# A change to a kernel

A Trainium2 kernel in Tile for eight cores. Each change is traced through the code before it is run; then its result is given, and at the end why.

## The inputs

From the reference program:

~~~python
kernel_name = 'mk_adaln_d1_jaxref_r8_4649f5'
~~~

The reference program's inputs, by name, type and shape, before any split over the cores:

~~~text
L0_attn_x: bfloat16 [4, 512, 256]
L0_attn_attn_norm_w: bfloat16 [256]
L0_attn_ffn_norm_w: bfloat16 [256]
L0_attn_w_qkv: bfloat16 [768, 256]
L0_attn_w_o: bfloat16 [256, 256]
L0_attn_w_up: bfloat16 [1024, 256]
L0_attn_w_down: bfloat16 [256, 512]
L0_ffn_Wg: bfloat16 [704, 256]
L0_ffn_Wu: bfloat16 [704, 256]
L0_ffn_Wd: bfloat16 [256, 704]
L0_ffn_Wr: bfloat16 [8, 256]
L0_ffn_Ag: bfloat16 [8, 16, 256]
L0_ffn_Bg: bfloat16 [8, 704, 16]
L0_ffn_Au: bfloat16 [8, 16, 256]
L0_ffn_Bu: bfloat16 [8, 704, 16]
L0_ffn_Ad: bfloat16 [8, 16, 704]
L0_ffn_Bd: bfloat16 [8, 256, 16]
L0_c: bfloat16 [4, 256]
L0_wmod: bfloat16 [256, 1536]
~~~

## The kernel

This version passes the check below.

~~~python
import ml_dtypes
import numpy as np
from concourse import mybir
from concourse.bass import MemoryType
BF = mybir.dt.bfloat16
F32 = mybir.dt.float32
F16 = mybir.dt.float16
ALU = mybir.AluOpType
ACT = mybir.ActivationFunctionType
AX = mybir.AxisListType
NEG = -1.0e30
EPS = 1e-5
def input_shard_spec():
    return {
        "L0_attn_x": (("core_a", "core_b"), "hbm", None),
        "L0_c": (("core_a", "core_b"), None),
    }
def _consts():
    p = np.arange(128)
    ident = np.eye(128)
    p32 = np.arange(32)
    tri = np.where(p32[None, :] > (p % 32)[:, None], NEG, 0.0)
    i32 = (p32[None, :] == (p % 32)[:, None]) * 1.0
    ones = np.ones((128, 128))
    lm = [np.where(p[None, :] > (p % 32)[:, None] + 32 * ch, NEG, 0.0) for ch in range(4)]
    half = (p // 4) % 2
    inv = 1.0 / 10000.0 ** ((p % 4) * 2 / 8.0)
    ang = inv[:, None] * p[None, :]
    cos = np.cos(ang)
    sin = np.sin(ang) * np.where(half == 1, 1.0, -1.0)[:, None]
    pm = ((p[:, None] // 8) % 4 == np.arange(4)[None, :]).astype(np.float64)
    iota = np.tile(np.repeat(np.arange(8.0), 16), (128, 1))
    bfc = np.concatenate([ident, tri, i32, ones] + lm, 1).astype(ml_dtypes.bfloat16)
    f32c = np.concatenate([cos, sin, pm, iota], 1).astype(np.float32)
    return bfc, f32c
def kernel(tc, ins, outs):
    nc = tc.nc
    V, S, G, T = nc.vector, nc.scalar, nc.gpsimd, nc.tensor
    out = outs[0]
    bfc, f32c = _consts()
    cb_d = nc.inline_tensor(bfc, name="cbf")
    cf_d = nc.inline_tensor(f32c, name="cf32")
    with (
        tc.sbuf_pool(name="w", bufs=1) as W,
        tc.sbuf_pool(name="a", bufs=1) as A,
        tc.sbuf_pool(name="r", bufs=3) as R,
        tc.psum_pool(name="ps", bufs=2) as P,
        nc.allow_non_contiguous_dma(reason="small loads"),
    ):
        def wt(name, shape, dt=BF):
            return W.tile(shape, dt, name=name)
        def at(name, shape, dt=BF):
            return A.tile(shape, dt, name=name)
        def bank(dt=F32):
            return P.tile([128, 512 if dt == F32 else 1024], dt, name="mm", bufs=4)
        def bank2():
            return P.tile([128, 2, 512], F32, name="s", bufs=2)
        D = nc.sync.dma_start
        cT = wt("cT", [128, 2])
        D(out=cT[:], in_=ins["L0_c"][:, :].rearrange("o (k p) -> p (o k)", p=128))
        x_sb = wt("x_sb", [128, 2, 256])
        nc.scalar.dma_start(out=x_sb[:], in_=ins["L0_attn_x"][:, :, :].rearrange("o (b p) d -> p (o b) d", p=128))
        wmod = wt("wmod", [128, 2, 1536])
        wsrc = ins["L0_wmod"][:, :].rearrange("(k p) n -> p k n", p=128)
        D(out=wmod[:, :, 0:512], in_=wsrc[:, :, 0:512])
        cbf = wt("cbf", [128, 832])
        D(out=cbf[:, 0:128], in_=cb_d[:, 0:128])
        nw = wt("nw", [128, 4])
        D(out=nw[:, 0:2], in_=ins["L0_attn_attn_norm_w"][:].rearrange("(k p) -> p k", p=128))
        D(out=nw[:, 2:4], in_=ins["L0_attn_ffn_norm_w"][:].rearrange("(k p) -> p k", p=128))
        def load(name, key, shape, pat, **kw):
            t = wt(name, shape)
            D(out=t[:], in_=ins[key][:, :].rearrange(pat, **kw))
            return t
        qkv_n = load("qkv_n", "L0_attn_w_qkv", [128, 6, 256], "(c p) h -> p c h", p=128)
        cf = wt("cf", [128, 388], F32)
        D(out=cf[:], in_=cf_d[:, :])
        D(out=cbf[:, 128:832], in_=cb_d[:, 128:832])
        D(out=wmod[:, :, 512:1536], in_=wsrc[:, :, 512:1536])
        wo_n = load("wo_n", "L0_attn_w_o", [128, 2, 256], "(c p) h -> p c h", p=128)
        up_n = load("up_n", "L0_attn_w_up", [128, 8, 256], "(c p) h -> p c h", p=128)
        dn_n = load("dn_n", "L0_attn_w_down", [128, 2, 512], "(c p) h -> p c h", p=128)
        wr_n = wt("wr_n", [8, 256])
        D(out=wr_n[:], in_=ins["L0_ffn_Wr"][:, :])
        ag_n = wt("ag_n", [128, 256])
        D(out=ag_n[:], in_=ins["L0_ffn_Ag"][:, :, :].rearrange("e r d -> (e r) d"))
        au_n = wt("au_n", [128, 256])
        D(out=au_n[:], in_=ins["L0_ffn_Au"][:, :, :].rearrange("e r d -> (e r) d"))
        def load704(name, key):
            t = wt(name, [128, 6, 256])
            D(out=t[:, 0:5, :], in_=ins[key][0:640, :].rearrange("(c p) h -> p c h", p=128))
            D(out=t[0:64, 5, :], in_=ins[key][640:704, :])
            return t
        wg_n = load704("wg_n", "L0_ffn_Wg")
        wu_n = load704("wu_n", "L0_ffn_Wu")
        def loadB(name, key):
            t = wt(name, [128, 6, 8, 16])
            for c in range(6):
                n = 128 if c < 5 else 64
                D(out=t[0:n, c], in_=ins[key][:, c * 128:c * 128 + n, :].rearrange("e f r -> f e r"))
            return t
        bg_n = loadB("bg_n", "L0_ffn_Bg")
        bu_n = loadB("bu_n", "L0_ffn_Bu")
        wd_n = load("wd_n", "L0_ffn_Wd", [128, 2, 704], "(c p) h -> p c h", p=128)
        ad_n = wt("ad_n", [128, 704])
        D(out=ad_n[:], in_=ins["L0_ffn_Ad"][:, :, :].rearrange("e r d -> (e r) d"))
        bd_n = wt("bd_n", [128, 2, 8, 16])
        for c in range(2):
            D(out=bd_n[:, c], in_=ins["L0_ffn_Bd"][:, c * 128:c * 128 + 128, :].rearrange("e f r -> f e r"))
        ident, tri, i32, ones = cbf[:, 0:128], cbf[:, 128:160], cbf[:, 160:192], cbf[:, 192:320]
        cosT, sinT, pm, iota = cf[:, 0:128], cf[:, 128:256], cf[:, 256:260], cf[:, 260:388]
        mhalf = wt("mhalf", [128, 1], F32)
        G.memset(mhalf[:], -0.5)
        def rstd(dst, var):
            t = R.tile([128, 1], F32, name="ve")
            V.tensor_scalar(t[:], var, EPS, None, ALU.add)
            G.tensor_tensor(dst, t[:], mhalf[:], ALU.pow)
        def mean_rstd(src, nm):
            st = R.tile([128, 6], F32, name="st")
            V.bn_stats(st[:], src)
            mv = R.tile([128, 2], F32, name="mv" + nm)
            V.bn_aggr(mv[:], st[:])
            rs = R.tile([128, 1], F32, name="rs" + nm)
            rstd(rs[:], mv[:, 1:2])
            return mv, rs
        th = at("th", [128, 2], F32)
        S.activation(th[:], cT[:], ACT.Tanh, scale=0.5)
        sc = at("sc", [128, 2], F32)
        V.tensor_scalar(sc[:], th[:], 1.0, 0.5, ALU.add, ALU.mult)
        V.tensor_tensor(sc[:], sc[:], cT[:], ALU.mult)
        shi = at("shi", [128, 2], F16)
        V.tensor_copy(shi[:], sc[:])
        shb = at("shb", [128, 4, 128], F16)
        for k in range(2):
            V.tensor_copy(shb[:, k], shi[:, k:k + 1].to_broadcast([128, 128]))
        pmod = bank()
        for i in range(2):
            T.matmul(pmod[:], lhsT=shb[:, i], rhs=wmod[:, i, 0:512], start=i == 0, stop=i == 1)
        stats = [mean_rstd(x_sb[:, b], "a") for b in range(2)]
        idh = wt("idh", [128, 128], F16)
        V.tensor_copy(idh[:], ident)
        nwf = wt("nwf", [128, 4], F32)
        G.tensor_copy(nwf[:], nw[:])
        ca1 = at("ca1", [128, 256], F32)
        V.tensor_scalar(ca1[:], pmod[:, 256:512], 1.0, None, ALU.add)
        flip = [0]
        def trans(dst, srcs, mult=None, pt=None):
            n = sum(s.shape[0] for s in srcs)
            k = srcs[0].shape[1]
            if pt is None:
                pt = bank(BF)
            o = 0
            for s in srcs:
                T.transpose(pt[0:k, o:o + s.shape[0]], s, ident[0:s.shape[0], 0:s.shape[0]])
                o += s.shape[0]
            flip[0] ^= 1
            if mult is not None:
                V.tensor_scalar(dst, pt[0:k, 0:n], mult, None, ALU.mult)
            elif flip[0]:
                S.copy(dst, pt[0:k, 0:n])
            else:
                V.tensor_copy(dst, pt[0:k, 0:n])
        qkvT = at("qkvT", [128, 2, 768])
        for kc in range(2):
            trans(qkvT[:, kc], [qkv_n[:, c, kc * 128:kc * 128 + 128] for c in range(6)])
        rotT = at("rotT", [128, 2, 512])
        for kc in range(2):
            a = qkvT[:, kc, 0:512].rearrange("p (h s d) -> p h s d", s=2, d=4)
            r = rotT[:, kc].rearrange("p (h s d) -> p h s d", s=2, d=4)
            for s in range(2):
                G.tensor_copy(r[:, :, s], a[:, :, 1 - s])
        def rms(dst, src):
            jk = R.tile([128, 256], F32, name="jk")
            ss = R.tile([128, 1], F32, name="ss")
            S.activation(jk[:], src, ACT.Square, scale=1.0 / 16, accum_out=ss[:])
            rs = R.tile([128, 1], F32, name="rsq")
            rstd(rs[:], ss[:])
            V.tensor_scalar(dst, src, rs[:], None, ALU.mult)
        def to_feature(dst, ts, src, scale, bias=None):
            pt = bank(F16)
            for kc in range(2):
                T.transpose(pt[:, kc * 128:kc * 128 + 128], src[:, kc * 128:kc * 128 + 128], idh[:])
            if bias is None:
                V.tensor_scalar(dst[:, 0, ts], pt[:, 0:128], scale[:, 0:1], None, ALU.mult)
                S.activation(dst[:, 1, ts], pt[:, 128:256], ACT.Copy, scale=scale[:, 1:2])
            else:
                V.tensor_scalar(dst[:, 0, ts], pt[:, 0:128], scale[:, 0:1], bias[:, 0:1], ALU.mult, ALU.add)
                S.activation(dst[:, 1, ts], pt[:, 128:256], ACT.Identity, scale=scale[:, 1:2], bias=bias[:, 1:2])
        TS = [slice(0, 128), slice(128, 256)]
        h = at("h", [128, 2, 256], F32)
        hT = at("hT", [128, 2, 256], F16)
        for b in range(2):
            mv, rs = stats[b]
            xn = R.tile([128, 256], F32, name="xn")
            V.scalar_tensor_tensor(xn[:], x_sb[:, b], mv[:, 0:1], ca1[:], ALU.subtract, ALU.mult)
            V.scalar_tensor_tensor(h[:, b], xn[:], rs[:], pmod[:, 0:256], ALU.mult, ALU.add)
            hn = R.tile([128, 256], F16, name="hn")
            rms(hn[:], h[:, b])
            to_feature(hT, TS[b], hn, nwf[:, 0:2])
        qkT = at("qkT", [128, 4, 256], F16)
        mqk = at("mqk", [128, 4, 2, 4, 128], F16)
        for c in (2, 0, 3, 1):
            pa = bank()
            for w, o in ((qkvT, 0), (rotT, 256)):
                for kc in range(2):
                    T.matmul(pa[:, o:o + 256], lhsT=w[:, kc, c * 128:c * 128 + 128], rhs=hT[:, kc], start=kc == 0, stop=kc == 1)
            t1 = R.tile([128, 2, 128], F32, name="t1")
            V.tensor_tensor(t1[:], pa[:, 0:256].rearrange("p (b t) -> p b t", b=2), cosT.unsqueeze(1).to_broadcast([128, 2, 128]), ALU.mult)
            t2 = R.tile([128, 2, 128], F32, name="t2")
            V.tensor_tensor(t2[:], pa[:, 256:512].rearrange("p (b t) -> p b t", b=2), sinT.unsqueeze(1).to_broadcast([128, 2, 128]), ALU.mult)
            E = V if c >= 2 else G
            E.tensor_tensor(qkT[:, c], t1[:].rearrange("p b t -> p (b t)"), t2[:].rearrange("p b t -> p (b t)"), ALU.add)
            q3 = qkT[:, c].rearrange("p (b t) -> p b t", b=2)
            for j in range(4):
                if c >= 2 and j < 2:
                    V.tensor_scalar(mqk[:, c, :, j], q3, pm[:, j:j + 1], None, ALU.mult)
                elif j >= 2:
                    S.activation(mqk[:, c, :, j], q3, ACT.Copy, scale=pm[:, j:j + 1])
                else:
                    G.tensor_scalar(mqk[:, c, :, j], q3, pm[:, j:j + 1], None, ALU.mult)
        v9 = at("v9", [128, 2, 32, 9], F16)
        G.memset(v9[:], 1.0)
        for b in range(2):
            pv = bank()
            for kc in range(2):
                T.matmul(pv[:, 0:256], lhsT=hT[:, kc, TS[b]], rhs=qkvT[:, kc, 512:768], start=kc == 0, stop=kc == 1)
            S.copy(v9[:, b, :, 0:8], pv[:, 0:256].rearrange("p (h d) -> p h d", d=8))
        GR = [slice(32 * g, 32 * g + 32) for g in range(4)]
        nm = at("nm", [128, 2, 2, 4, 4])
        dg = at("dg", [128, 2, 8, 4, 32])
        def pass1(dst, b, c, ch):
            n = 32 * ch + 32
            for ps in GR:
                T.matmul(dst[ps], lhsT=qkT[ps, c, b * 128 + 32 * ch:b * 128 + 32 * ch + 32], rhs=mqk[ps, 2 + c, b, :, 0:n], start=True, stop=False, skip_group_check=True)
            d4 = dst.rearrange("p (j k) -> p j k", j=4)
            for ps in GR:
                T.matmul(d4[ps, :, n - 32:n], lhsT=ident[ps, ps], rhs=tri[ps].unsqueeze(1).to_broadcast([32, 4, 32]), start=False, stop=True, skip_group_check=True)
        def rmax(dst, src, k):
            V.tensor_reduce(dst, src.rearrange("p (j k) -> p j k", k=k), AX.X, ALU.max, negate=True)
        def maxima(b):
            for c in range(2):
                xa = bank2()
                pass1(xa[:, 0], b, c, 3)
                rmax(nm[:, b, c, :, 3], xa[:, 0], 128)
                pass1(xa[:, 1, 0:384], b, c, 2)
                pass1(xa[:, 1, 384:512], b, c, 0)
                rmax(nm[:, b, c, :, 2], xa[:, 1, 0:384], 96)
                rmax(nm[:, b, c, :, 0], xa[:, 1, 384:512], 32)
            xb = bank()
            for c in range(2):
                pass1(xb[:, 256 * c:256 * c + 256], b, c, 1)
            V.tensor_reduce(nm[:, b, :, :, 1], xb[:].rearrange("p (c j k) -> p c j k", c=2, k=64), AX.X, ALU.max, negate=True)
            V.tensor_tensor(dg[:, b].rearrange("p a h q -> p (a h) q"), nm[:, b].rearrange("p c j h -> p (c j h)").unsqueeze(2).to_broadcast([128, 32, 32]),
                            i32.unsqueeze(1).to_broadcast([128, 32, 32]), ALU.mult)
        pTs = {}
        def probs(b, c, g2):
            if b not in pTs:
                pTs[b] = A.tile([128, 32, 128], F16, name="pT%d" % b)
            pT = pTs[b]
            s2 = bank2()
            for gi in range(2):
                ps = GR[g2 * 2 + gi]
                T.matmul(s2[:, gi], lhsT=ones[ps], rhs=dg[ps, b, 4 * c:4 * c + 4].rearrange("p j h q -> p (j h q)"), start=True, stop=False, skip_group_check=True)
            for ch in range(4):
                for gi in range(2):
                    ps = GR[g2 * 2 + gi]
                    T.matmul(s2[:, gi].rearrange("p (j h q) -> p j h q", j=4, h=4)[:, :, ch], lhsT=cbf[ps, 320 + 128 * ch:448 + 128 * ch],
                             rhs=i32[ps].unsqueeze(1).to_broadcast([32, 4, 32]), start=False, stop=False, skip_group_check=True)
            for gi in range(2):
                ps = GR[g2 * 2 + gi]
                T.matmul(s2[:, gi], lhsT=qkT[ps, 2 + c, TS[b]], rhs=mqk[ps, c, b], start=False, stop=True, skip_group_check=True)
            h0 = c * 16 + g2 * 8
            S.activation(pT[:, h0:h0 + 8].rearrange("p a k -> p (a k)"), s2[:].rearrange("p a k -> p (a k)"), ACT.Exp, scale=8 ** -0.5)
        ctxT = at("ctxT", [128, 2, 256], F16)
        woT = at("woT", [128, 2, 256])
        upT = at("upT", [128, 2, 1024])
        dnT = at("dnT", [128, 4, 256])
        x2 = at("x2", [128, 2, 256], F32)
        x2T = at("x2T", [128, 2, 256], F16)
        def context(b):
            pT = pTs[b]
            cx = bank()
            for hh in range(32):
                T.matmul(cx[:, hh * 9:hh * 9 + 9], lhsT=pT[:, hh], rhs=v9[:, b, hh], start=True, stop=True)
            cx3 = cx[:, 0:288].rearrange("p (h d) -> p h d", d=9)
            rc = R.tile([128, 32, 1], F32, name="rc")
            V.reciprocal(rc[:], cx3[:, :, 8:9])
            cn = R.tile([128, 256], F16, name="cn")
            V.tensor_tensor(cn[:].rearrange("p (h d) -> p h d", d=8), cx3[:, :, 0:8], rc[:].to_broadcast([128, 32, 8]), ALU.mult)
            pt = bank(F16)
            for kc in range(2):
                T.transpose(pt[:, kc * 128:kc * 128 + 128], cn[:, kc * 128:kc * 128 + 128], idh[:])
            V.tensor_copy(ctxT[:, :, TS[b]], pt[:, 0:256].rearrange("p (k t) -> p k t", k=2))
            po = bank()
            for kc in range(2):
                T.matmul(po[:, 0:256], lhsT=ctxT[:, kc, TS[b]], rhs=woT[:, kc], start=kc == 0, stop=kc == 1)
            V.tensor_tensor(x2[:, b], h[:, b], po[:, 0:256], ALU.add)
            hn = R.tile([128, 256], F16, name="hn")
            rms(hn[:], x2[:, b])
            to_feature(x2T, TS[b], hn, nwf[:, 2:4])
        maxima(0)
        probs(0, 0, 0)
        probs(0, 0, 1)
        maxima(1)
        probs(0, 1, 0)
        probs(0, 1, 1)
        for kc in range(2):
            trans(woT[:, kc], [wo_n[:, c, kc * 128:kc * 128 + 128] for c in range(2)])
        context(0)
        for c in range(2):
            for g2 in range(2):
                probs(1, c, g2)
        context(1)
        V.tensor_tensor(sc[:], sc[:], shi[:], ALU.subtract)
        for k in range(2):
            V.tensor_copy(shb[:, 2 + k], sc[:, k:k + 1].to_broadcast([128, 128]))
        gs = []
        for o in (512, 1280):
            pg = bank()
            for i in range(4):
                T.matmul(pg[:, 0:256], lhsT=shb[:, i], rhs=wmod[:, i % 2, o:o + 256], start=i == 0, stop=i == 3)
            gr = R.tile([128, 256], F32, name="gr")
            S.copy(gr[:], pg[:, 0:256])
            sg = R.tile([128, 256], F32, name="sg")
            G.tensor_scalar(sg[:], gr[:], 0.0, 2.0, ALU.is_ge, ALU.mult)
            G.tensor_scalar(sg[:], sg[:], -1.0, None, ALU.add)
            ab = R.tile([128, 256], F32, name="ab")
            V.scalar_tensor_tensor(ab[:], gr[:], -1.0, gr[:], ALU.mult, ALU.max)
            V.tensor_scalar(ab[:], ab[:], 0.25, None, ALU.max)
            gt = at("gate%d" % o, [128, 256], F32)
            G.tensor_tensor(gt[:], sg[:], ab[:], ALU.mult)
            gs.append(gt)
        ga, gb = gs
        mc = bank()
        for j, n in enumerate((3, 4)):
            for kc in range(2):
                for i in range(2):
                    T.matmul(mc[:, 2 * j + kc:2 * j + kc + 1], lhsT=wmod[:, i, n * 256 + kc * 128:n * 256 + kc * 128 + 128],
                             rhs=shi[:, i:i + 1], start=i == 0, stop=i == 1)
        modc = at("modc", [128, 4], F32)
        V.tensor_copy(modc[:, 0:2], mc[:, 0:2])
        V.tensor_scalar(modc[:, 2:4], mc[:, 2:4], 1.0, None, ALU.add)
        for kc in range(2):
            trans(upT[:, kc], [up_n[:, c, kc * 128:kc * 128 + 128] for c in range(8)])
        trans(dnT[:].rearrange("p a b -> p (a b)"), [dn_n[:, o, f * 128:f * 128 + 128] for f in range(4) for o in range(2)])
        aT = at("aT", [128, 4, 256], F16)
        xg = at("xg", [128, 2, 256], F32)
        x3 = at("x3", [128, 2, 256], F32)
        h2T = at("h2T", [128, 2, 256], F16)
        oh = at("oh", [128, 2, 2, 128])
        ow = at("ow", [128, 2, 2, 128])
        def mlp(b):
            G.tensor_tensor(xg[:, b], x2[:, b], ga[:], ALU.mult)
            G.tensor_tensor(xg[:, b], xg[:, b], x_sb[:, b], ALU.add)
            for f in range(4):
                pg = bank()
                for o, fo in ((0, f), (128, 4 + f)):
                    for kc in range(2):
                        T.matmul(pg[:, o:o + 128], lhsT=upT[:, kc, fo * 128:fo * 128 + 128], rhs=x2T[:, kc, TS[b]], start=kc == 0, stop=kc == 1)
                sg = R.tile([128, 128], F32, name="slu")
                S.activation(sg[:], pg[:, 0:128], ACT.Silu)
                V.scalar_tensor_tensor(aT[:, f, TS[b]], sg[:], 2.0 ** -6, pg[:, 128:256], ALU.mult, ALU.mult)
            pd = bank()
            for f in range(4):
                T.matmul(pd[:, 0:256], lhsT=aT[:, f, TS[b]], rhs=dnT[:, f], start=f == 0, stop=f == 3)
            t = R.tile([128, 256], F32, name="t3")
            V.scalar_tensor_tensor(t[:], pd[:, 0:256], 64.0, ga[:], ALU.mult, ALU.mult)
            V.tensor_tensor(x3[:, b], t[:], xg[:, b], ALU.add)
            mv, rs = mean_rstd(x3[:, b], "b")
            hn = R.tile([128, 256], F16, name="hn")
            V.tensor_scalar(hn[:], x3[:, b], mv[:, 0:1], rs[:], ALU.subtract, ALU.mult)
            to_feature(h2T, TS[b], hn, modc[:, 2:4], modc[:, 0:2])
        zT = at("zT", [128, 2, 2, 128], F16)
        zm = at("zm", [128, 2, 2, 2, 128])
        mw = at("mw", [128, 2, 2, 128])
        def router(b):
            pl = bank()
            for kc in range(2):
                T.matmul(pl[:, 0:8], lhsT=h2T[:, kc, TS[b]], rhs=arT[:, kc, 256:264], start=kc == 0, stop=kc == 1)
            m8 = R.tile([128, 8], F32, name="m8")
            V.max(m8[:], pl[:, 0:8])
            ix = R.tile([128, 8], mybir.dt.uint32, name="ix")
            V.max_index(ix[:], m8[:], pl[:, 0:8])
            ixf = R.tile([128, 8], F32, name="ixf")
            V.tensor_copy(ixf[:], ix[:])
            for k in range(2):
                V.tensor_scalar(oh[:, b, k], iota, ixf[:, k:k + 1], None, ALU.is_equal)
            pz = bank()
            for i in range(2):
                for kc in range(2):
                    T.matmul(pz[:, i * 128:i * 128 + 128], lhsT=arT[:, kc, i * 128:i * 128 + 128], rhs=h2T[:, kc, TS[b]], start=kc == 0, stop=kc == 1)
            S.copy(zT[:, b].rearrange("p a b -> p (a b)"), pz[:, 0:256])
            pm1 = bank()
            for k in range(2):
                T.matmul(pm1[:, k * 128:k * 128 + 128], lhsT=oh[:, b, k], rhs=ident, start=True, stop=True)
            V.tensor_tensor(zm[:, b], pm1[:, 0:256].rearrange("p (k t) -> p k t", k=2).unsqueeze(1).to_broadcast([128, 2, 2, 128]),
                            zT[:, b].unsqueeze(2).to_broadcast([128, 2, 2, 128]), ALU.mult)
            d8 = R.tile([128, 8], F32, name="d8")
            V.tensor_scalar(d8[:], m8[:], m8[:, 0:1], None, ALU.subtract)
            t8 = R.tile([128, 8], F32, name="t8")
            S.activation(t8[:], d8[:], ACT.Tanh, scale=0.5)
            u8 = R.tile([128, 8], F32, name="u8")
            V.tensor_scalar(u8[:], t8[:], -1.0, 1.0, ALU.mult, ALU.add)
            V.reciprocal(u8[:], u8[:])
            e8 = R.tile([128, 8], F32, name="e8")
            V.scalar_tensor_tensor(e8[:], t8[:], 1.0, u8[:], ALU.add, ALU.mult)
            sm = R.tile([128, 1], F32, name="sm")
            V.tensor_reduce(sm[:], e8[:], AX.X, ALU.add)
            V.reciprocal(sm[:], sm[:])
            V.tensor_scalar(e8[:, 0:2], e8[:, 0:2], sm[:], None, ALU.mult)
            for k in range(2):
                V.tensor_scalar(ow[:, b, k], iota, ixf[:, k:k + 1], e8[:, k:k + 1], ALU.is_equal, ALU.mult)
            pm2 = bank()
            for k in range(2):
                T.matmul(pm2[:, k * 128:k * 128 + 128], lhsT=ow[:, b, k], rhs=ident, start=True, stop=True)
            S.copy(mw[:, b].rearrange("p a b -> p (a b)"), pm2[:, 0:256])
        gT = at("gT", [128, 2, 704])
        uT = at("uT", [128, 2, 704])
        arT = at("arT", [128, 2, 264])
        bgT = at("bgT", [128, 704])
        buT = at("buT", [128, 704])
        wdT = at("wdT", [128, 6, 256])
        adT = at("adT", [128, 6, 128])
        bdT = at("bdT", [128, 256])
        mlp(0)
        for kc in range(2):
            ks = slice(kc * 128, kc * 128 + 128)
            trans(arT[:, kc], [ag_n[:, ks], au_n[:, ks], wr_n[:, ks]])
        router(0)
        mlp(1)
        router(1)
        for dst, src in ((gT, wg_n), (uT, wu_n)):
            for kc in range(2):
                trans(dst[:, kc], [src[0:(128 if c < 5 else 64), c, kc * 128:kc * 128 + 128] for c in range(6)])
        for dst, src in ((bgT, bg_n), (buT, bu_n)):
            trans(dst[:], [src[0:(128 if c < 5 else 64), c].rearrange("p e r -> p (e r)") for c in range(6)], mult=2.0)
        trans(adT[:, 0:5].rearrange("p a b -> p (a b)"), [ad_n[:, f * 128:f * 128 + 128] for f in range(5)])
        trans(adT[0:64, 5], [ad_n[:, 640:704]])
        trans(wdT[:, 0:4].rearrange("p a b -> p (a b)"), [wd_n[:, o, f * 128:f * 128 + 128] for f in range(4) for o in range(2)])
        trans(wdT[:, 4], [wd_n[:, o, 512:640] for o in range(2)])
        trans(wdT[0:64, 5], [wd_n[:, o, 640:704] for o in range(2)])
        trans(bdT[:], [bd_n[:, c].rearrange("p e r -> p (e r)") for c in range(2)], mult=2.0)
        hb = at("hb", [128, 2, 6, 128])
        hs = at("hs", [128, 2, 6, 256])
        mine = at("mine", [128, 2, 256])
        every = at("every", [128, 8, 512])
        def moe(b):
            pzd = bank()
            for f in range(6):
                n = 128 if f < 5 else 64
                fs = slice(f * 128, f * 128 + n)
                pk = bank2()
                pb = pk[:, 0]
                for i, w in enumerate((gT, uT)):
                    for kc in range(2):
                        T.matmul(pb[0:n, i * 128:i * 128 + 128], lhsT=w[:, kc, fs], rhs=h2T[:, kc, TS[b]], start=kc == 0, stop=kc == 1)
                sl = [pk[0:n, 1, 256 * i:256 * i + 256] for i in range(2)]
                zr = [zm[:, b, i].rearrange("p k t -> p (k t)") for i in range(2)]
                if n == 128:
                    b16 = R.tile([128, 2, 128], F16, name="b16")
                    S.copy(b16[:].rearrange("p a b -> p (a b)"), pb[:, 0:256])
                for i, (w, lb) in enumerate(((gT, bgT), (uT, buT))):
                    T.matmul(sl[i], lhsT=lb[:, fs], rhs=zr[i], start=True, stop=False)
                    if n == 128:
                        T.matmul(sl[i], lhsT=idh[:], rhs=b16[:, i].unsqueeze(1).to_broadcast([128, 2, 128]), start=False, stop=True)
                    else:
                        for kc in range(2):
                            T.matmul(sl[i], lhsT=w[:, kc, fs], rhs=h2T[:, kc, TS[b]].unsqueeze(1).to_broadcast([128, 2, 128]), start=False, stop=kc == 1)
                sg = R.tile([128, 128], F32, name="slu")
                S.activation(sg[0:n], pb[0:n, 0:128], ACT.Silu)
                V.tensor_tensor(hb[0:n, b, f], sg[0:n], pb[0:n, 128:256], ALU.mult)
                sk = R.tile([128, 256], F32, name="slk")
                S.activation(sk[0:n], pk[0:n, 1, 0:256], ACT.Silu)
                V.tensor_tensor(hs[0:n, b, f], sk[0:n], pk[0:n, 1, 256:512], ALU.mult)
                T.matmul(pzd[:, 0:256], lhsT=adT[0:n, f], rhs=hs[0:n, b, f], start=f == 0, stop=f == 5)
            pf = bank()
            for f in range(6):
                n = 128 if f < 5 else 64
                T.matmul(pf[:, 0:256], lhsT=hb[0:n, b, f], rhs=wdT[0:n, f], start=f == 0, stop=False)
            zd = R.tile([128, 2, 128], BF, name="zd")
            V.tensor_tensor(zd[:].rearrange("p a b -> p (a b)"), pzd[:, 0:256], mw[:, b].rearrange("p a b -> p (a b)"), ALU.mult)
            for k in range(2):
                T.matmul(pf[:, 0:256], lhsT=zd[:, k], rhs=bdT[:], start=False, stop=k == 1)
            t = R.tile([128, 256], F32, name="t3")
            V.tensor_tensor(t[:], pf[:, 0:256], gb[:], ALU.mult)
            V.tensor_tensor(mine[:, b], t[:], x3[:, b], ALU.add)
        for b in range(2):
            moe(b)
        with tc.collective(replica_groups=[list(range(8))], shared_outs=[every[:]], sems=1) as cc:
            (recv,) = cc.sems
            cc.remote_dma_broadcast_einops(every[:], mine[:].rearrange("p a b -> p (a b)"), remote_sem=recv, repeat="R p f -> S p R f")
            cc.wait_inc(recv, 16, acquire=[every[:]])
        nc.sync.dma_start(out=out[:, :, :].rearrange("b (h k p) d -> p (b h) k d", h=2, k=2), in_=every[:].rearrange("p r (k d) -> p r k d", k=2))
~~~

## The check

Each version is built for the chip and then run in the instruction-level simulator with its race detector on. The run must end, and the outputs must be finite and agree with the reference within bounds. A version can fail by a data race, a semaphore race, a deadlock, NaN or inf, wrong values, a read of memory that it has not written, or a refusal by the build. The simulator fills memory that was never written with NaN and refuses most reads of bytes that still belong to an earlier tile. Tile gives a tile its slot at its first write; tiles of one tag take their slots in the order in which the code first writes them, while other ready work may be reordered; a deadlock over slots is found when the kernel is built.

## Change 1, to the kernel above

~~~diff
--- before.py
+++ after.py
@@ -22,6 +22,8 @@
     tri = np.where(p32[None, :] > (p % 32)[:, None], NEG, 0.0)
     i32 = (p32[None, :] == (p % 32)[:, None]) * 1.0
     ones = np.ones((128, 128))
+    perm = np.zeros((128, 128))
+    perm[p ^ 4, p] = 1.0
     lm = [np.where(p[None, :] > (p % 32)[:, None] + 32 * ch, NEG, 0.0) for ch in range(4)]
     half = (p // 4) % 2
     inv = 1.0 / 10000.0 ** ((p % 4) * 2 / 8.0)
@@ -30,7 +32,7 @@
     sin = np.sin(ang) * np.where(half == 1, 1.0, -1.0)[:, None]
     pm = ((p[:, None] // 8) % 4 == np.arange(4)[None, :]).astype(np.float64)
     iota = np.tile(np.repeat(np.arange(8.0), 16), (128, 1))
-    bfc = np.concatenate([ident, tri, i32, ones] + lm, 1).astype(ml_dtypes.bfloat16)
+    bfc = np.concatenate([ident, perm, tri, i32, ones] + lm, 1).astype(ml_dtypes.bfloat16)
     f32c = np.concatenate([cos, sin, pm, iota], 1).astype(np.float32)
     return bfc, f32c
 def kernel(tc, ins, outs):
@@ -52,9 +54,9 @@
         def at(name, shape, dt=BF):
             return A.tile(shape, dt, name=name)
         def bank(dt=F32):
-            return P.tile([128, 512 if dt == F32 else 1024], dt, name="mm", bufs=4)
-        def bank2():
-            return P.tile([128, 2, 512], F32, name="s", bufs=2)
+            return P.tile([128, 512 if dt == F32 else 1024], dt, name="mm", bufs=7)
+        def wbank(dt=F32):
+            return P.tile([128, 512 if dt == F32 else 1024], dt, name="wt", bufs=1)
         D = nc.sync.dma_start
         cT = wt("cT", [128, 2])
         D(out=cT[:], in_=ins["L0_c"][:, :].rearrange("o (k p) -> p (o k)", p=128))
@@ -63,8 +65,8 @@
         wmod = wt("wmod", [128, 2, 1536])
         wsrc = ins["L0_wmod"][:, :].rearrange("(k p) n -> p k n", p=128)
         D(out=wmod[:, :, 0:512], in_=wsrc[:, :, 0:512])
-        cbf = wt("cbf", [128, 832])
-        D(out=cbf[:, 0:128], in_=cb_d[:, 0:128])
+        cbf = wt("cbf", [128, 960])
+        D(out=cbf[:, 0:256], in_=cb_d[:, 0:256])
         nw = wt("nw", [128, 4])
         D(out=nw[:, 0:2], in_=ins["L0_attn_attn_norm_w"][:].rearrange("(k p) -> p k", p=128))
         D(out=nw[:, 2:4], in_=ins["L0_attn_ffn_norm_w"][:].rearrange("(k p) -> p k", p=128))
@@ -75,7 +77,7 @@
         qkv_n = load("qkv_n", "L0_attn_w_qkv", [128, 6, 256], "(c p) h -> p c h", p=128)
         cf = wt("cf", [128, 388], F32)
         D(out=cf[:], in_=cf_d[:, :])
-        D(out=cbf[:, 128:832], in_=cb_d[:, 128:832])
+        D(out=cbf[:, 256:960], in_=cb_d[:, 256:960])
         D(out=wmod[:, :, 512:1536], in_=wsrc[:, :, 512:1536])
         wo_n = load("wo_n", "L0_attn_w_o", [128, 2, 256], "(c p) h -> p c h", p=128)
         up_n = load("up_n", "L0_attn_w_up", [128, 8, 256], "(c p) h -> p c h", p=128)
@@ -107,7 +109,7 @@
         bd_n = wt("bd_n", [128, 2, 8, 16])
         for c in range(2):
             D(out=bd_n[:, c], in_=ins["L0_ffn_Bd"][:, c * 128:c * 128 + 128, :].rearrange("e f r -> f e r"))
-        ident, tri, i32, ones = cbf[:, 0:128], cbf[:, 128:160], cbf[:, 160:192], cbf[:, 192:320]
+        ident, perm, tri, i32, ones = cbf[:, 0:128], cbf[:, 128:256], cbf[:, 256:288], cbf[:, 288:320], cbf[:, 320:448]
         cosT, sinT, pm, iota = cf[:, 0:128], cf[:, 128:256], cf[:, 256:260], cf[:, 260:388]
         mhalf = wt("mhalf", [128, 1], F32)
         G.memset(mhalf[:], -0.5)
@@ -144,11 +146,10 @@
         ca1 = at("ca1", [128, 256], F32)
         V.tensor_scalar(ca1[:], pmod[:, 256:512], 1.0, None, ALU.add)
         flip = [0]
-        def trans(dst, srcs, mult=None, pt=None):
+        def trans(dst, srcs, mult=None):
             n = sum(s.shape[0] for s in srcs)
             k = srcs[0].shape[1]
-            if pt is None:
-                pt = bank(BF)
+            pt = wbank(BF)
             o = 0
             for s in srcs:
                 T.transpose(pt[0:k, o:o + s.shape[0]], s, ident[0:s.shape[0], 0:s.shape[0]])
@@ -160,15 +161,6 @@
                 S.copy(dst, pt[0:k, 0:n])
             else:
                 V.tensor_copy(dst, pt[0:k, 0:n])
-        qkvT = at("qkvT", [128, 2, 768])
-        for kc in range(2):
-            trans(qkvT[:, kc], [qkv_n[:, c, kc * 128:kc * 128 + 128] for c in range(6)])
-        rotT = at("rotT", [128, 2, 512])
-        for kc in range(2):
-            a = qkvT[:, kc, 0:512].rearrange("p (h s d) -> p h s d", s=2, d=4)
-            r = rotT[:, kc].rearrange("p (h s d) -> p h s d", s=2, d=4)
-            for s in range(2):
-                G.tensor_copy(r[:, :, s], a[:, :, 1 - s])
         def rms(dst, src):
             jk = R.tile([128, 256], F32, name="jk")
             ss = R.tile([128, 1], F32, name="ss")
@@ -197,6 +189,20 @@
             hn = R.tile([128, 256], F16, name="hn")
             rms(hn[:], h[:, b])
             to_feature(hT, TS[b], hn, nwf[:, 0:2])
+        qkvT = at("qkvT", [128, 2, 768])
+        rotT = at("rotT", [128, 2, 512])
+        for kc in range(2):
+            ks = slice(kc * 128, kc * 128 + 128)
+            pt = bank(BF)
+            for c in range(6):
+                T.transpose(pt[:, c * 128:c * 128 + 128], qkv_n[:, c, ks], ident)
+            S.copy(qkvT[:, kc], pt[:, 0:768])
+        for kc in range(2):
+            ks = slice(kc * 128, kc * 128 + 128)
+            pr = bank()
+            for c in range(4):
+                T.matmul(pr[:, c * 128:c * 128 + 128], lhsT=qkv_n[:, c, ks], rhs=perm, start=True, stop=True)
+            S.copy(rotT[:, kc], pr[:])
         qkT = at("qkT", [128, 4, 256], F16)
         mqk = at("mqk", [128, 4, 2, 4, 128], F16)
         for c in (2, 0, 3, 1):
@@ -212,12 +218,10 @@
             E.tensor_tensor(qkT[:, c], t1[:].rearrange("p b t -> p (b t)"), t2[:].rearrange("p b t -> p (b t)"), ALU.add)
             q3 = qkT[:, c].rearrange("p (b t) -> p b t", b=2)
             for j in range(4):
-                if c >= 2 and j < 2:
+                if c >= 2:
                     V.tensor_scalar(mqk[:, c, :, j], q3, pm[:, j:j + 1], None, ALU.mult)
-                elif j >= 2:
+                else:
                     S.activation(mqk[:, c, :, j], q3, ACT.Copy, scale=pm[:, j:j + 1])
-                else:
-                    G.tensor_scalar(mqk[:, c, :, j], q3, pm[:, j:j + 1], None, ALU.mult)
         v9 = at("v9", [128, 2, 32, 9], F16)
         G.memset(v9[:], 1.0)
         for b in range(2):
@@ -237,40 +241,36 @@
                 T.matmul(d4[ps, :, n - 32:n], lhsT=ident[ps, ps], rhs=tri[ps].unsqueeze(1).to_broadcast([32, 4, 32]), start=False, stop=True, skip_group_check=True)
         def rmax(dst, src, k):
             V.tensor_reduce(dst, src.rearrange("p (j k) -> p j k", k=k), AX.X, ALU.max, negate=True)
-        def maxima(b):
-            for c in range(2):
-                xa = bank2()
-                pass1(xa[:, 0], b, c, 3)
-                rmax(nm[:, b, c, :, 3], xa[:, 0], 128)
-                pass1(xa[:, 1, 0:384], b, c, 2)
-                pass1(xa[:, 1, 384:512], b, c, 0)
-                rmax(nm[:, b, c, :, 2], xa[:, 1, 0:384], 96)
-                rmax(nm[:, b, c, :, 0], xa[:, 1, 384:512], 32)
-            xb = bank()
-            for c in range(2):
-                pass1(xb[:, 256 * c:256 * c + 256], b, c, 1)
-            V.tensor_reduce(nm[:, b, :, :, 1], xb[:].rearrange("p (c j k) -> p c j k", c=2, k=64), AX.X, ALU.max, negate=True)
-            V.tensor_tensor(dg[:, b].rearrange("p a h q -> p (a h) q"), nm[:, b].rearrange("p c j h -> p (c j h)").unsqueeze(2).to_broadcast([128, 32, 32]),
-                            i32.unsqueeze(1).to_broadcast([128, 32, 32]), ALU.mult)
-        pTs = {}
-        def probs(b, c, g2):
-            if b not in pTs:
-                pTs[b] = A.tile([128, 32, 128], F16, name="pT%d" % b)
+        def maxima(b, c):
+            for chs in ((3,), (2, 0), (1,)):
+                xa = bank()
+                o = 0
+                for ch in chs:
+                    n = 128 * ch + 128
+                    pass1(xa[:, o:o + n], b, c, ch)
+                    o += n
+                o = 0
+                for ch in chs:
+                    n = 128 * ch + 128
+                    rmax(nm[:, b, c, :, ch], xa[:, o:o + n], n // 4)
+                    o += n
+            V.tensor_tensor(dg[:, b, 4 * c:4 * c + 4].rearrange("p a h q -> p (a h) q"), nm[:, b, c].rearrange("p j h -> p (j h)").unsqueeze(2).to_broadcast([128, 16, 32]),
+                            i32.unsqueeze(1).to_broadcast([128, 16, 32]), ALU.mult)
+        pTs = [A.tile([128, 32, 128], F16, name="pT%d" % b) for b in range(2)]
+        def probs(b, c):
             pT = pTs[b]
-            s2 = bank2()
-            for gi in range(2):
-                ps = GR[g2 * 2 + gi]
-                T.matmul(s2[:, gi], lhsT=ones[ps], rhs=dg[ps, b, 4 * c:4 * c + 4].rearrange("p j h q -> p (j h q)"), start=True, stop=False, skip_group_check=True)
+            s2 = [bank() for g in range(4)]
+            for g, ps in enumerate(GR):
+                T.matmul(s2[g][:], lhsT=ones[ps], rhs=dg[ps, b, 4 * c:4 * c + 4].rearrange("p j h q -> p (j h q)"), start=True, stop=False, skip_group_check=True)
             for ch in range(4):
-                for gi in range(2):
-                    ps = GR[g2 * 2 + gi]
-                    T.matmul(s2[:, gi].rearrange("p (j h q) -> p j h q", j=4, h=4)[:, :, ch], lhsT=cbf[ps, 320 + 128 * ch:448 + 128 * ch],
+                for g, ps in enumerate(GR):
+                    T.matmul(s2[g][:].rearrange("p (j h q) -> p j h q", j=4, h=4)[:, :, ch], lhsT=cbf[ps, 448 + 128 * ch:576 + 128 * ch],
                              rhs=i32[ps].unsqueeze(1).to_broadcast([32, 4, 32]), start=False, stop=False, skip_group_check=True)
-            for gi in range(2):
-                ps = GR[g2 * 2 + gi]
-                T.matmul(s2[:, gi], lhsT=qkT[ps, 2 + c, TS[b]], rhs=mqk[ps, c, b], start=False, stop=True, skip_group_check=True)
-            h0 = c * 16 + g2 * 8
-            S.activation(pT[:, h0:h0 + 8].rearrange("p a k -> p (a k)"), s2[:].rearrange("p a k -> p (a k)"), ACT.Exp, scale=8 ** -0.5)
+            for g, ps in enumerate(GR):
+                T.matmul(s2[g][:], lhsT=qkT[ps, 2 + c, TS[b]], rhs=mqk[ps, c, b], start=False, stop=True, skip_group_check=True)
+            for g in range(4):
+                h0 = c * 16 + g * 4
+                S.activation(pT[:, h0:h0 + 4].rearrange("p a k -> p (a k)"), s2[g][:], ACT.Exp, scale=8 ** -0.5)
         ctxT = at("ctxT", [128, 2, 256], F16)
         woT = at("woT", [128, 2, 256])
         upT = at("upT", [128, 2, 1024])
@@ -298,51 +298,6 @@
             hn = R.tile([128, 256], F16, name="hn")
             rms(hn[:], x2[:, b])
             to_feature(x2T, TS[b], hn, nwf[:, 2:4])
-        maxima(0)
-        probs(0, 0, 0)
-        probs(0, 0, 1)
-        maxima(1)
-        probs(0, 1, 0)
-        probs(0, 1, 1)
-        for kc in range(2):
-            trans(woT[:, kc], [wo_n[:, c, kc * 128:kc * 128 + 128] for c in range(2)])
-        context(0)
-        for c in range(2):
-            for g2 in range(2):
-                probs(1, c, g2)
-        context(1)
-        V.tensor_tensor(sc[:], sc[:], shi[:], ALU.subtract)
-        for k in range(2):
-            V.tensor_copy(shb[:, 2 + k], sc[:, k:k + 1].to_broadcast([128, 128]))
-        gs = []
-        for o in (512, 1280):
-            pg = bank()
-            for i in range(4):
-                T.matmul(pg[:, 0:256], lhsT=shb[:, i], rhs=wmod[:, i % 2, o:o + 256], start=i == 0, stop=i == 3)
-            gr = R.tile([128, 256], F32, name="gr")
-            S.copy(gr[:], pg[:, 0:256])
-            sg = R.tile([128, 256], F32, name="sg")
-            G.tensor_scalar(sg[:], gr[:], 0.0, 2.0, ALU.is_ge, ALU.mult)
-            G.tensor_scalar(sg[:], sg[:], -1.0, None, ALU.add)
-            ab = R.tile([128, 256], F32, name="ab")
-            V.scalar_tensor_tensor(ab[:], gr[:], -1.0, gr[:], ALU.mult, ALU.max)
-            V.tensor_scalar(ab[:], ab[:], 0.25, None, ALU.max)
-            gt = at("gate%d" % o, [128, 256], F32)
-            G.tensor_tensor(gt[:], sg[:], ab[:], ALU.mult)
-            gs.append(gt)
-        ga, gb = gs
-        mc = bank()
-        for j, n in enumerate((3, 4)):
-            for kc in range(2):
-                for i in range(2):
-                    T.matmul(mc[:, 2 * j + kc:2 * j + kc + 1], lhsT=wmod[:, i, n * 256 + kc * 128:n * 256 + kc * 128 + 128],
-                             rhs=shi[:, i:i + 1], start=i == 0, stop=i == 1)
-        modc = at("modc", [128, 4], F32)
-        V.tensor_copy(modc[:, 0:2], mc[:, 0:2])
-        V.tensor_scalar(modc[:, 2:4], mc[:, 2:4], 1.0, None, ALU.add)
-        for kc in range(2):
-            trans(upT[:, kc], [up_n[:, c, kc * 128:kc * 128 + 128] for c in range(8)])
-        trans(dnT[:].rearrange("p a b -> p (a b)"), [dn_n[:, o, f * 128:f * 128 + 128] for f in range(4) for o in range(2)])
         aT = at("aT", [128, 4, 256], F16)
         xg = at("xg", [128, 2, 256], F32)
         x3 = at("x3", [128, 2, 256], F32)
@@ -414,32 +369,77 @@
             for k in range(2):
                 T.matmul(pm2[:, k * 128:k * 128 + 128], lhsT=ow[:, b, k], rhs=ident, start=True, stop=True)
             S.copy(mw[:, b].rearrange("p a b -> p (a b)"), pm2[:, 0:256])
-        gT = at("gT", [128, 2, 704])
-        uT = at("uT", [128, 2, 704])
-        arT = at("arT", [128, 2, 264])
-        bgT = at("bgT", [128, 704])
-        buT = at("buT", [128, 704])
-        wdT = at("wdT", [128, 6, 256])
-        adT = at("adT", [128, 6, 128])
-        bdT = at("bdT", [128, 256])
+        with tc.high_priority(-4000):
+            for kc in range(2):
+                trans(woT[:, kc], [wo_n[:, c, kc * 128:kc * 128 + 128] for c in range(2)])
+            V.tensor_tensor(sc[:], sc[:], shi[:], ALU.subtract)
+            for k in range(2):
+                V.tensor_copy(shb[:, 2 + k], sc[:, k:k + 1].to_broadcast([128, 128]))
+            gs = []
+            for o in (512, 1280):
+                pg = wbank()
+                for i in range(4):
+                    T.matmul(pg[:, 0:256], lhsT=shb[:, i], rhs=wmod[:, i % 2, o:o + 256], start=i == 0, stop=i == 3)
+                gr = R.tile([128, 256], F32, name="gr")
+                S.copy(gr[:], pg[:, 0:256])
+                sg = R.tile([128, 256], F32, name="sg")
+                G.tensor_scalar(sg[:], gr[:], 0.0, 2.0, ALU.is_ge, ALU.mult)
+                G.tensor_scalar(sg[:], sg[:], -1.0, None, ALU.add)
+                ab = R.tile([128, 256], F32, name="ab")
+                V.scalar_tensor_tensor(ab[:], gr[:], -1.0, gr[:], ALU.mult, ALU.max)
+                V.tensor_scalar(ab[:], ab[:], 0.25, None, ALU.max)
+                gt = at("gate%d" % o, [128, 256], F32)
+                G.tensor_tensor(gt[:], sg[:], ab[:], ALU.mult)
+                gs.append(gt)
+            ga, gb = gs
+            mc = wbank()
+            for j, n in enumerate((3, 4)):
+                for kc in range(2):
+                    for i in range(2):
+                        T.matmul(mc[:, 2 * j + kc:2 * j + kc + 1], lhsT=wmod[:, i, n * 256 + kc * 128:n * 256 + kc * 128 + 128],
+                                 rhs=shi[:, i:i + 1], start=i == 0, stop=i == 1)
+            modc = at("modc", [128, 4], F32)
+            V.tensor_copy(modc[:, 0:2], mc[:, 0:2])
+            V.tensor_scalar(modc[:, 2:4], mc[:, 2:4], 1.0, None, ALU.add)
+            for kc in range(2):
+                trans(upT[:, kc], [up_n[:, c, kc * 128:kc * 128 + 128] for c in range(8)])
+            trans(dnT[:].rearrange("p a b -> p (a b)"), [dn_n[:, o, f * 128:f * 128 + 128] for f in range(4) for o in range(2)])
+            gT = at("gT", [128, 2, 704])
+            uT = at("uT", [128, 2, 704])
+            arT = at("arT", [128, 2, 264])
+            bgT = at("bgT", [128, 704])
+            buT = at("buT", [128, 704])
+            wdT = at("wdT", [128, 6, 256])
+            adT = at("adT", [128, 6, 128])
+            bdT = at("bdT", [128, 256])
+            for kc in range(2):
+                ks = slice(kc * 128, kc * 128 + 128)
+                trans(arT[:, kc], [ag_n[:, ks], au_n[:, ks], wr_n[:, ks]])
+            for dst, src in ((gT, wg_n), (uT, wu_n)):
+                for kc in range(2):
+                    trans(dst[:, kc], [src[0:(128 if c < 5 else 64), c, kc * 128:kc * 128 + 128] for c in range(6)])
+            for dst, src in ((bgT, bg_n), (buT, bu_n)):
+                trans(dst[:], [src[0:(128 if c < 5 else 64), c].rearrange("p e r -> p (e r)") for c in range(6)], mult=2.0)
+            trans(adT[:, 0:5].rearrange("p a b -> p (a b)"), [ad_n[:, f * 128:f * 128 + 128] for f in range(5)])
+            trans(adT[0:64, 5], [ad_n[:, 640:704]])
+            trans(wdT[:, 0:4].rearrange("p a b -> p (a b)"), [wd_n[:, o, f * 128:f * 128 + 128] for f in range(4) for o in range(2)])
+            trans(wdT[:, 4], [wd_n[:, o, 512:640] for o in range(2)])
+            trans(wdT[0:64, 5], [wd_n[:, o, 640:704] for o in range(2)])
+            trans(bdT[:], [bd_n[:, c].rearrange("p e r -> p (e r)") for c in range(2)], mult=2.0)
+        maxima(0, 0)
+        maxima(0, 1)
+        probs(0, 0)
+        maxima(1, 0)
+        probs(0, 1)
+        maxima(1, 1)
+        probs(1, 0)
+        context(0)
+        probs(1, 1)
+        context(1)
         mlp(0)
-        for kc in range(2):
-            ks = slice(kc * 128, kc * 128 + 128)
-            trans(arT[:, kc], [ag_n[:, ks], au_n[:, ks], wr_n[:, ks]])
         router(0)
         mlp(1)
         router(1)
-        for dst, src in ((gT, wg_n), (uT, wu_n)):
-            for kc in range(2):
-                trans(dst[:, kc], [src[0:(128 if c < 5 else 64), c, kc * 128:kc * 128 + 128] for c in range(6)])
-        for dst, src in ((bgT, bg_n), (buT, bu_n)):
-            trans(dst[:], [src[0:(128 if c < 5 else 64), c].rearrange("p e r -> p (e r)") for c in range(6)], mult=2.0)
-        trans(adT[:, 0:5].rearrange("p a b -> p (a b)"), [ad_n[:, f * 128:f * 128 + 128] for f in range(5)])
-        trans(adT[0:64, 5], [ad_n[:, 640:704]])
-        trans(wdT[:, 0:4].rearrange("p a b -> p (a b)"), [wd_n[:, o, f * 128:f * 128 + 128] for f in range(4) for o in range(2)])
-        trans(wdT[:, 4], [wd_n[:, o, 512:640] for o in range(2)])
-        trans(wdT[0:64, 5], [wd_n[:, o, 640:704] for o in range(2)])
-        trans(bdT[:], [bd_n[:, c].rearrange("p e r -> p (e r)") for c in range(2)], mult=2.0)
         hb = at("hb", [128, 2, 6, 128])
         hs = at("hs", [128, 2, 6, 256])
         mine = at("mine", [128, 2, 256])
@@ -449,12 +449,12 @@
             for f in range(6):
                 n = 128 if f < 5 else 64
                 fs = slice(f * 128, f * 128 + n)
-                pk = bank2()
-                pb = pk[:, 0]
+                pb = bank()
+                pk = bank()
                 for i, w in enumerate((gT, uT)):
                     for kc in range(2):
                         T.matmul(pb[0:n, i * 128:i * 128 + 128], lhsT=w[:, kc, fs], rhs=h2T[:, kc, TS[b]], start=kc == 0, stop=kc == 1)
-                sl = [pk[0:n, 1, 256 * i:256 * i + 256] for i in range(2)]
+                sl = [pk[0:n, 256 * i:256 * i + 256] for i in range(2)]
                 zr = [zm[:, b, i].rearrange("p k t -> p (k t)") for i in range(2)]
                 if n == 128:
                     b16 = R.tile([128, 2, 128], F16, name="b16")
@@ -470,8 +470,8 @@
                 S.activation(sg[0:n], pb[0:n, 0:128], ACT.Silu)
                 V.tensor_tensor(hb[0:n, b, f], sg[0:n], pb[0:n, 128:256], ALU.mult)
                 sk = R.tile([128, 256], F32, name="slk")
-                S.activation(sk[0:n], pk[0:n, 1, 0:256], ACT.Silu)
-                V.tensor_tensor(hs[0:n, b, f], sk[0:n], pk[0:n, 1, 256:512], ALU.mult)
+                S.activation(sk[0:n], pk[0:n, 0:256], ACT.Silu)
+                V.tensor_tensor(hs[0:n, b, f], sk[0:n], pk[0:n, 256:512], ALU.mult)
                 T.matmul(pzd[:, 0:256], lhsT=adT[0:n, f], rhs=hs[0:n, b, f], start=f == 0, stop=f == 5)
             pf = bank()
             for f in range(6):
~~~

### Trace

1. The diff, hunk by hunk.
- `_consts`: adds `perm` with `perm[p ^ 4, p] = 1.0`, placed after `ident` in `bfc`.
- Pools: `bank` goes from bufs=4 to bufs=7 (tag `mm`); `bank2` (tag `s`) goes; `wbank` (tag `wt`, bufs=1) arrives.
- `cbf` grows to 960 columns; its two loads split at 256; the slices move.
- `trans` always takes `wbank(BF)` and loses `pt=`.
- `qkvT` is transposed after the `hT` loop, into `bank(BF)`; `rotT` comes from a matmul with `perm` and `S.copy`, not from GpSimd copies.
- `mqk`: c >= 2 on V, the rest on S.
- `maxima(b, c)` uses up to 512 columns of a `bank()`; `probs(b, c)` uses four banks; both `pT` tiles are made up front.
- Gates, `modc` and all weight transposes but those into `qkvT` move into `with tc.high_priority(-4000)`, before the attention calls.
- `moe`: `pb` and `pk` become separate banks.

2. Constant columns. Widths are 128 + 128 + 32 + 32 + 128 + 4*128 = 960. `tri` is 256:288, `i32` 288:320, `ones` 320:448, and the masks start at 448. In `probs`, ch=0 reads 448:576 and ch=3 reads 832:960, the last column included. The loads 0:256 and 256:960 cover everything once, so no constant is read unwritten.

3. PSUM space. A `bank()` is 512*4 = 2048 bytes in F32, or 1024*2 = 2048 in a 2-byte type, which is one bank. Seven `mm` plus one `wt` make 8, and the Trainium skill's PSUM page gives 8 banks of 2 KiB per partition. It fits exactly. SBUF grows by 256 bytes per partition in `cbf`; no sum is needed.

4. Does the `perm` matmul give the old `rotT`? Out[m, n] = sum over k of `qkv_n[k, c, ks]` times `perm[k, n]`, and only k = n ^ 4 contributes, so column n holds `qkvT` column n ^ 4. The old copy exchanged the two 4-wide halves of each 8, the same index. c = 0..3 fill columns 0:512 of `pr`; each is its own start/stop group on disjoint columns, so a later `start` clearing bits harms no open sum. One product of a bf16 value by 1.0 returns to bf16 exactly. `perm` is loaded with the first 256 columns. The values are equal.

5. `qkvT`: six transposes of bf16 into a bf16 bank, columns 0:768 of 1024, then `S.copy` of 768 columns. Both are written before the `for c in (2, 0, 3, 1)` loop and before `pv` reads columns 512:768. ScalarE may read PSUM. GpSimd now only touches SBUF tiles such as `t1`, `t2`, `gr`, `sg`, so it meets no PSUM operand.

6. `mqk` by c: c=2 and 3 use V for j=0..3, c=0 and 1 use S for j=0..3. All 16 blocks are written, with a 0/1 scale, as before.

7. `maxima`, first trip chs=(3,): n=512, `pass1` uses 32*3+32=128 keys per j, 4*128=512 columns; `rmax` k=128. Trip (2, 0): ch=2 takes 0:384 with k=96, then ch=0 takes 384:512 with k=32. Trip (1,): 256 columns, k=64. Does the `start=True` of ch=0 spoil ch=2 in the shared bank? The ch=2 group ends with its `stop=True` tri matmuls before ch=0 starts, and only bits are cleared, not data. All four entries of `nm[:, b, c, :, ch]` are written before `dg` for 4c:4c+4 is formed; 4 j by 4 h gives the 16 rows of the broadcast.

8. Is there a row-tile collision in `pass1`? Each g reads partitions 32g and writes output partitions 32g, so different row tiles stay in different quadrants. In `probs`, the output spans all 128 partitions, so distinct row tiles must not share a bank: `s2` holds four separate tiles, and every matmul of g goes to `s2[g]`. The PSUM page's warning about two row tiles in one bank and quadrant is thereby met.

9. `probs` accumulation per bank: `ones` with start=True over 512 columns, four masks with start=False on strided columns, the scores with stop=True. Only one group is open in a bank. `h0 = c * 16 + g * 4`: c=0,g=0 gives 0; c=1,g=3 gives 28, rows 28:32. All 32 heads are written. This matches the old c*16 + g2*8 + gi*4.

10. Call order: `context(0)` follows probs (0,0) and (0,1); `context(1)` follows (1,0) and (1,1). Each `probs(b, c)` follows `maxima(b, c)`. The pT tiles are single-use names, taking slots at their first Exp.

11. Can slots deadlock? Tag `mm`: `probs` needs 4 of 7 banks; its releases need only Exp. `pmod` stays live through the two `h` rows, whose reads need `x_sb`, `ca1` and stats, no later bank. `moe` holds `pzd`, `pb`, `pk`, then `pf` after `pb` and `pk` are drained. `context` needs `woT`, and `mlp` needs `upT`, `dnT`, `ga`; these come through tag `wt`.
Tag `wt`: one bank, filled and copied out in turn. Its inputs are loaded weights, `ident`, `sc`, `shi`, `shb`; none comes from a tile allocated later in `mm`. Its R tags `gr`, `sg`, `ab` are used nowhere else (`mlp` and `moe` use `slu`, `slk`). So the deferred chain can always advance, and `po` waits without a cycle.

12. Does the lowered priority let a reader pass its writer? In code order the block writes `woT`, `ga`, `gb`, `modc`, `arT`, `gT` and the rest before `context(0)`, `mlp(0)`, `router(0)` and `moe(0)`, so Tile sees each as an ordinary dependence. Python names read in closures are bound before the first call. The block changes `sc` in place only after `shi` was taken, and `shb[:, 2 + k]` is disjoint from the halves `pmod` read. The Trainium skill does not say how `tc.high_priority` treats a negative number; the printed lines show only a scheduling hint.

13. `moe`: `pb[0:n]` and `pk[0:n]` are written over exactly the partitions and columns read, at f=0 (128) and at f=5 (64, where `b16` is skipped). No index to the old middle dimension remains. The `pzd` accumulation keeps its own bank. The collective tail is unchanged.

14. Weighing. No wrong index, unwritten read, bank conflict or cycle was found. The riskiest new access is the four-bank `probs` group beside a single `wt` bank; `s2 = [bank() for g in range(4)]` under bufs=7 closes it, with an independent `wt` chain. The leftover doubt is the builder's acceptance of the negative priority. The forecast is a pass.

Verdict before the run: it passes the check (chance of passing: 85 in 100).

### Result

The version passed the check.

## Why change 1 passed

A near version read memory that it had not written, or went out of bounds:

~~~text
concourse.bass_interp.WorkerFailure: Worker process crashed during simulation: 1 (exit code 1), 2 (exit code 1), 3 (exit code 1), 4 (exit code 1), 5 (exit code 1), 6 (exit code 1), 7 (exit code 1), 8 (exit code 1)
Worker 1 raised RuntimeError: Attempt to read data for sbuf tensor woT_338 (id: 74) accessed memory that's uninitialized
(The other workers' errors are in this exception's `raised`, and on stderr.)
~~~

From that version to this one:

~~~diff
--- before.py
+++ after.py
@@ -299,48 +299,4 @@
             rms(hn[:], x2[:, b])
             to_feature(x2T, TS[b], hn, nwf[:, 2:4])
-        maxima(0, 0)
-        maxima(0, 1)
-        probs(0, 0)
-        maxima(1, 0)
-        probs(0, 1)
-        maxima(1, 1)
-        probs(1, 0)
-        context(0)
-        probs(1, 1)
-        context(1)
-        for kc in range(2):
-            trans(woT[:, kc], [wo_n[:, c, kc * 128:kc * 128 + 128] for c in range(2)])
-        V.tensor_tensor(sc[:], sc[:], shi[:], ALU.subtract)
-        for k in range(2):
-            V.tensor_copy(shb[:, 2 + k], sc[:, k:k + 1].to_broadcast([128, 128]))
-        gs = []
-        for o in (512, 1280):
-            pg = wbank()
-            for i in range(4):
-                T.matmul(pg[:, 0:256], lhsT=shb[:, i], rhs=wmod[:, i % 2, o:o + 256], start=i == 0, stop=i == 3)
-            gr = R.tile([128, 256], F32, name="gr")
-            S.copy(gr[:], pg[:, 0:256])
-            sg = R.tile([128, 256], F32, name="sg")
-            G.tensor_scalar(sg[:], gr[:], 0.0, 2.0, ALU.is_ge, ALU.mult)
-            G.tensor_scalar(sg[:], sg[:], -1.0, None, ALU.add)
-            ab = R.tile([128, 256], F32, name="ab")
-            V.scalar_tensor_tensor(ab[:], gr[:], -1.0, gr[:], ALU.mult, ALU.max)
-            V.tensor_scalar(ab[:], ab[:], 0.25, None, ALU.max)
-            gt = at("gate%d" % o, [128, 256], F32)
-            G.tensor_tensor(gt[:], sg[:], ab[:], ALU.mult)
-            gs.append(gt)
-        ga, gb = gs
-        mc = wbank()
-        for j, n in enumerate((3, 4)):
-            for kc in range(2):
-                for i in range(2):
-                    T.matmul(mc[:, 2 * j + kc:2 * j + kc + 1], lhsT=wmod[:, i, n * 256 + kc * 128:n * 256 + kc * 128 + 128],
-                             rhs=shi[:, i:i + 1], start=i == 0, stop=i == 1)
-        modc = at("modc", [128, 4], F32)
-        V.tensor_copy(modc[:, 0:2], mc[:, 0:2])
-        V.tensor_scalar(modc[:, 2:4], mc[:, 2:4], 1.0, None, ALU.add)
-        for kc in range(2):
-            trans(upT[:, kc], [up_n[:, c, kc * 128:kc * 128 + 128] for c in range(8)])
-        trans(dnT[:].rearrange("p a b -> p (a b)"), [dn_n[:, o, f * 128:f * 128 + 128] for f in range(4) for o in range(2)])
         aT = at("aT", [128, 4, 256], F16)
         xg = at("xg", [128, 2, 256], F32)
@@ -414,26 +370,71 @@
                 T.matmul(pm2[:, k * 128:k * 128 + 128], lhsT=ow[:, b, k], rhs=ident, start=True, stop=True)
             S.copy(mw[:, b].rearrange("p a b -> p (a b)"), pm2[:, 0:256])
-        gT = at("gT", [128, 2, 704])
-        uT = at("uT", [128, 2, 704])
-        arT = at("arT", [128, 2, 264])
-        bgT = at("bgT", [128, 704])
-        buT = at("buT", [128, 704])
-        wdT = at("wdT", [128, 6, 256])
-        adT = at("adT", [128, 6, 128])
-        bdT = at("bdT", [128, 256])
-        for kc in range(2):
-            ks = slice(kc * 128, kc * 128 + 128)
-            trans(arT[:, kc], [ag_n[:, ks], au_n[:, ks], wr_n[:, ks]])
-        for dst, src in ((gT, wg_n), (uT, wu_n)):
-            for kc in range(2):
-                trans(dst[:, kc], [src[0:(128 if c < 5 else 64), c, kc * 128:kc * 128 + 128] for c in range(6)])
-        for dst, src in ((bgT, bg_n), (buT, bu_n)):
-            trans(dst[:], [src[0:(128 if c < 5 else 64), c].rearrange("p e r -> p (e r)") for c in range(6)], mult=2.0)
-        trans(adT[:, 0:5].rearrange("p a b -> p (a b)"), [ad_n[:, f * 128:f * 128 + 128] for f in range(5)])
-        trans(adT[0:64, 5], [ad_n[:, 640:704]])
-        trans(wdT[:, 0:4].rearrange("p a b -> p (a b)"), [wd_n[:, o, f * 128:f * 128 + 128] for f in range(4) for o in range(2)])
-        trans(wdT[:, 4], [wd_n[:, o, 512:640] for o in range(2)])
-        trans(wdT[0:64, 5], [wd_n[:, o, 640:704] for o in range(2)])
-        trans(bdT[:], [bd_n[:, c].rearrange("p e r -> p (e r)") for c in range(2)], mult=2.0)
+        with tc.high_priority(-4000):
+            for kc in range(2):
+                trans(woT[:, kc], [wo_n[:, c, kc * 128:kc * 128 + 128] for c in range(2)])
+            V.tensor_tensor(sc[:], sc[:], shi[:], ALU.subtract)
+            for k in range(2):
+                V.tensor_copy(shb[:, 2 + k], sc[:, k:k + 1].to_broadcast([128, 128]))
+            gs = []
+            for o in (512, 1280):
+                pg = wbank()
+                for i in range(4):
+                    T.matmul(pg[:, 0:256], lhsT=shb[:, i], rhs=wmod[:, i % 2, o:o + 256], start=i == 0, stop=i == 3)
+                gr = R.tile([128, 256], F32, name="gr")
+                S.copy(gr[:], pg[:, 0:256])
+                sg = R.tile([128, 256], F32, name="sg")
+                G.tensor_scalar(sg[:], gr[:], 0.0, 2.0, ALU.is_ge, ALU.mult)
+                G.tensor_scalar(sg[:], sg[:], -1.0, None, ALU.add)
+                ab = R.tile([128, 256], F32, name="ab")
+                V.scalar_tensor_tensor(ab[:], gr[:], -1.0, gr[:], ALU.mult, ALU.max)
+                V.tensor_scalar(ab[:], ab[:], 0.25, None, ALU.max)
+                gt = at("gate%d" % o, [128, 256], F32)
+                G.tensor_tensor(gt[:], sg[:], ab[:], ALU.mult)
+                gs.append(gt)
+            ga, gb = gs
+            mc = wbank()
+            for j, n in enumerate((3, 4)):
+                for kc in range(2):
+                    for i in range(2):
+                        T.matmul(mc[:, 2 * j + kc:2 * j + kc + 1], lhsT=wmod[:, i, n * 256 + kc * 128:n * 256 + kc * 128 + 128],
+                                 rhs=shi[:, i:i + 1], start=i == 0, stop=i == 1)
+            modc = at("modc", [128, 4], F32)
+            V.tensor_copy(modc[:, 0:2], mc[:, 0:2])
+            V.tensor_scalar(modc[:, 2:4], mc[:, 2:4], 1.0, None, ALU.add)
+            for kc in range(2):
+                trans(upT[:, kc], [up_n[:, c, kc * 128:kc * 128 + 128] for c in range(8)])
+            trans(dnT[:].rearrange("p a b -> p (a b)"), [dn_n[:, o, f * 128:f * 128 + 128] for f in range(4) for o in range(2)])
+            gT = at("gT", [128, 2, 704])
+            uT = at("uT", [128, 2, 704])
+            arT = at("arT", [128, 2, 264])
+            bgT = at("bgT", [128, 704])
+            buT = at("buT", [128, 704])
+            wdT = at("wdT", [128, 6, 256])
+            adT = at("adT", [128, 6, 128])
+            bdT = at("bdT", [128, 256])
+            for kc in range(2):
+                ks = slice(kc * 128, kc * 128 + 128)
+                trans(arT[:, kc], [ag_n[:, ks], au_n[:, ks], wr_n[:, ks]])
+            for dst, src in ((gT, wg_n), (uT, wu_n)):
+                for kc in range(2):
+                    trans(dst[:, kc], [src[0:(128 if c < 5 else 64), c, kc * 128:kc * 128 + 128] for c in range(6)])
+            for dst, src in ((bgT, bg_n), (buT, bu_n)):
+                trans(dst[:], [src[0:(128 if c < 5 else 64), c].rearrange("p e r -> p (e r)") for c in range(6)], mult=2.0)
+            trans(adT[:, 0:5].rearrange("p a b -> p (a b)"), [ad_n[:, f * 128:f * 128 + 128] for f in range(5)])
+            trans(adT[0:64, 5], [ad_n[:, 640:704]])
+            trans(wdT[:, 0:4].rearrange("p a b -> p (a b)"), [wd_n[:, o, f * 128:f * 128 + 128] for f in range(4) for o in range(2)])
+            trans(wdT[:, 4], [wd_n[:, o, 512:640] for o in range(2)])
+            trans(wdT[0:64, 5], [wd_n[:, o, 640:704] for o in range(2)])
+            trans(bdT[:], [bd_n[:, c].rearrange("p e r -> p (e r)") for c in range(2)], mult=2.0)
+        maxima(0, 0)
+        maxima(0, 1)
+        probs(0, 0)
+        maxima(1, 0)
+        probs(0, 1)
+        maxima(1, 1)
+        probs(1, 0)
+        context(0)
+        probs(1, 1)
+        context(1)
         mlp(0)
         router(0)
~~~

The place most easily broken is the order in which the code writes `woT`. `context(b)` reads it in `rhs=woT[:, kc]`, and its only writer is `trans(woT[:, kc], ...)`. In the passing version that call stands inside `with tc.high_priority(-4000):`, ahead of `maxima(0, 0)` and so ahead of `context(0)`. Tile derives read-after-write edges from accesses in traced order, so the `po` matmul waits for the copy into `woT`, however late the lowered priority lets that copy run.

The near version called `context(0)` and `context(1)` first and put the `trans(woT[:, kc], ...)` loop after them. Its read had no earlier writer, hence no edge, and the message names it: "sbuf tensor woT_338 ... accessed memory that's uninitialized". The move leaves late scheduling to the priority hint, whose effect on timing is not shown here, while program order stays writer first. The rule, that dependences follow program order, comes from Tile's access tracking; the message confirms it.

The second risk is PSUM: seven `mm` banks and one `wt` bank fill the eight, and `s2 = [bank() for g in range(4)]` gives each row tile of `probs` its own bank.

On a chip. No chip run of this version is shown, and a pass in the simulator leaves that open.

The trace in hindsight. The forecast was right. Step 12 decided it: the block writes `woT` before `context(0)`, so the read gets its dependence. Step 14 nevertheless named the four-bank `probs` group as the riskiest access, while the near version broke on `woT`.

Step 11's claim that the tags `gr`, `sg` and `ab` are used nowhere else stands: `mlp` and `moe` assign `sg = R.tile(..., name="slu")`, so their tag is `slu`.

The doubt in steps 12 and 14 about a negative priority is settled: the build accepted it and the values were right. Step 11's slot reasoning agrees with the build finding no deadlock.

To carry over. When work is deferred by lowering its priority, check that each tile's writer still stands in program order before its first reader: Tile orders a read only after writes already traced.
